# A change to a kernel

A Trainium2 kernel in raw Bass. Each change is traced through the code before it is run; then its result is given, and at the end why.

## The inputs

From the reference program:

~~~python
kernel_name = 'mk_audio_tower_d1_tok_audfeat512_r4_d1231c'
~~~

The reference program's inputs, by name, type and shape:

~~~text
x: float32 [32, 256, 128]
L0_tok_W: float32 [640, 128]
L0_tok_b: float32 [128]
L0_attn_w_qkv: float32 [128, 384]
L0_attn_w_out: float32 [128, 128]
L0_attn_b_out: float32 [128]
L0_attn_gamma: float32 [128]
L0_attn_beta: float32 [128]
L0_ffn_Wr: float32 [128, 8]
L0_ffn_br: float32 [8]
L0_ffn_W1: float32 [8, 128, 128]
L0_ffn_b1: float32 [8, 128]
L0_ffn_W2: float32 [8, 128, 128]
L0_ffn_b2: float32 [8, 128]
~~~

## The kernel

This version passes the check below. Parts that the changes do not touch are left out, as marked.

~~~python
from contextlib import ExitStack
import concourse.bass as bass
from concourse import mybir
F32 = mybir.dt.float32
BF16 = mybir.dt.bfloat16
I32 = mybir.dt.int32
ALU = mybir.AluOpType
ACT = mybir.ActivationFunctionType
AX = mybir.AxisListType
EPS = 1e-5
HEADS = 8
NEG = -1e30
UNROLL = 4
def build(nc, x, tok_w, tok_b, w_qkv, w_out, b_out, gamma, beta, w_r, b_r, w_1, b_1, w_2, b_2, out):
    NB, TIN, D = x.shape
    TAPS = tok_w.shape[0] // D
    T = TIN - TAPS + 1
    HALF = T // 2
    HD = D // HEADS
    E = w_r.shape[1]
    TOKENS = NB * T
    TRI = 3 * HALF
    REC = 2 * D + 2
    GATE, IDCOL = 2 * D, 2 * D + 1
    BIN = 64 * 128
    TILES = TOKENS // 128 + E - 1
# ... lines 27 to 32 stand in the diff
    LAST = 7
    assert TOKENS % 128 == 0 and T % 2 == 0 and TOKENS + 128 <= BIN and D == 128 and E == 8
    bins = nc.dram_tensor("bins", [E * BIN + 128, REC], F32, kind="Internal").ap()
    splits = nc.dram_tensor("splits", [2, 2 * PARTS, 128, T], BF16, kind="Internal").ap()
    with ExitStack() as ctx:
        def sb(name, shape, dt=F32):
            return ctx.enter_context(nc.sbuf_tensor(name, shape, dt))
        def sem(name):
            return ctx.enter_context(nc.semaphore(name))
        tok_w_sb = sb("tok_w_sb", [128, TAPS, D])
        w_qkv_sb = sb("w_qkv_sb", [128, 3 * D])
        w_out_sb = sb("w_out_sb", [128, D])
        gamma_sb = sb("gamma_sb", [128, 1])
        beta_sb = sb("beta_sb", [128, 1])
        tok_b_sb = sb("tok_b_sb", [128, D])
        b_out_sb = sb("b_out_sb", [1, D])
        w_r_sb = sb("w_r_sb", [128, D])
# ... lines 50 to 63 left out
        ident_bf = sb("ident_bf", [128, 128], BF16)
        causal = sb("causal", [128, 2, HALF], BF16)
        before = sb("before", [128, HALF], BF16)
        ones_bf = sb("ones_bf", [128, HALF], BF16)
# ... lines 68 to 76 left out
        next_slot = sb("next_slot", [128, E])
        blank = sb("blank", [128, REC])
        xt = sb("xt", [128, 4, 2, D])
        xT = sb("xT", [128, 2, TIN])
        h = sb("h", [128, 2, 2, D])
        stats = sb("stats", [128, 2, 6])
        mv = sb("mv", [128, 2, 2, 2])
        var_e = sb("var_e", [128, 4])
        rstd = sb("rstd", [128, 2, 4])
        one_r = sb("one_r", [128, 2])
        neg_m = sb("neg_m", [128, 2])
        neg_mr = sb("neg_mr", [128, 2])
        base_h = sb("base_h", [128, 2, D])
        base = sb("base", [128, NB, 2, D])
        z = sb("z", [128, 2, 2, D])
        zT = sb("zT", [128, 2, T])
        qk = sb("qk", [128, 2, 2, T])
        rest = sb("rest", [128, 2, 2, T])
        parts = sb("parts", [128, 2, 2 * PARTS, T], BF16)
# ... lines 96 to 101 stand in the diff
        nmax_parts = sb("nmax_parts", [128, 2, 2, PARTS, HEADS], BF16)
        nmaxT = sb("nmaxT", [PARTS * HEADS, 2, T], BF16)
        P = sb("P", [128, HEADS, TRI])
        oT = sb("oT", [128, 2, T])
        rsum = sb("rsum", [128, 16])
        cn = sb("cn", [128, 2, 2, D])
        cT = sb("cT", [128, 2, T])
        rec = sb("rec", [128, 4, 2, REC])
        stats2 = sb("stats2", [128, 2, 6])
        mv2 = sb("mv2", [128, 2, 2, 2])
        var2_e = sb("var2_e", [128, 2])
        rstd2 = sb("rstd2", [128, 2, 2])
        neg_m2 = sb("neg_m2", [128, 2])
        neg_mz2 = sb("neg_mz2", [128, 2, 2])
        z3T = sb("z3T", [128, 2, T])
        lmax = sb("lmax", [128, 2])
# ... lines 118 to 123 left out
        pos = sb("pos", [128, 2, E])
# ... lines 125 to 135 left out
        count_i = sb("count_i", [1, E], I32)
        tiles_i = sb("tiles_i", [1, E], I32)
        tiles_f = sb("tiles_f", [1, E])
        skip = sb("skip", [1, E])
        tiles_end = sb("tiles_end", [1, E])
        one_e = sb("one_e", [1, E])
        tile_no_i = sb("tile_no_i", [1, TILES], I32)
        tile_no = sb("tile_no", [1, TILES])
        passed = sb("passed", [1, TILES, E])
        skipped = sb("skipped", [1, TILES, E])
        expert_f = sb("expert_f", [1, TILES])
        start_f = sb("start_f", [1, TILES])
        row_f = sb("row_f", [1, TILES])
        row_i = sb("row_i", [1, TILES], I32)
        expert_i = sb("expert_i", [1, TILES], I32)
        tail_i = sb("tail_i", [1, E], I32)
# ... lines 152 to 158 stand in the diff
        s_setup = sem("s_setup")
        x_in = [sem(f"x_in{n}") for n in range(4)]
        xT_ps, xT_sb = sem("xT_ps"), sem("xT_sb")
        conv_ps, h_sb, st1, mv_sb = sem("conv_ps"), sem("h_sb"), sem("st1"), sem("mv_sb")
        pool_var, pool_rstd, pool_sc, base_part, base_sb = (sem(n) for n in ("pool_var", "pool_rstd", "pool_sc", "base_part", "base_sb"))
        z_sb, zT_ps, zT_sb = sem("z_sb"), sem("zT_ps"), sem("zT_sb")
        qk_ps, qk_sb, v_ps, v_sb = sem("qk_ps"), sem("qk_sb"), sem("v_ps"), sem("v_sb")
        part1, rest1, part2, part3 = sem("part1"), sem("rest1"), sem("part2"), sem("part3")
        split_out = [sem(f"split_out{n}") for n in range(2)]
        third_out = [sem(f"third_out{n}") for n in range(2)]
        stack_in = [sem(f"stack_in{n}") for n in range(2)]
        nat_ps, max_sb = sem("nat_ps"), sem("max_sb")
        nm_sb, nmp1, nmr1, nmp2, nmp3 = (sem(n) for n in ("nm_sb", "nmp1", "nmr1", "nmp2", "nmp3"))
        nmT_ps, nmT_sb = sem("nmT_ps"), sem("nmT_sb")
        max_in = [sem(f"max_in{n}") for n in range(2)]
        trn_ps, exp_sb, sel_sb, av_ps = sem("trn_ps"), sem("exp_sb"), sem("sel_sb"), sem("av_ps")
        oT_sb, o_ps, rsum_sb, cn_sb = sem("oT_sb"), sem("o_ps"), sem("rsum_sb"), sem("cn_sb")
        cT_ps, cT_sb, proj_ps, h2_sb = sem("cT_ps"), sem("cT_sb"), sem("proj_ps"), sem("h2_sb")
# ... lines 177 to 180 left out
        rank_ps, pos_sb, slots_moved, own_sb, slotf_sb, slot_sb = (sem(n) for n in ("rank_ps", "pos_sb", "slots_moved", "own_sb", "slotf_sb", "slot_sb"))
# ... lines 182 to 196 left out
        class Row:
# ... lines 198 to 201 left out
            def lag(self, d):
                return Row(self.k, self.r - d, self.unroll)
            def live(self, rows=NB):
                return not isinstance(self.k, int) or 0 <= self.n < rows
        def wait_apart(eng):
            eng.sem_inc(passed_waits, 1)
        def wait(eng, s, b, per=1, upto=None, rows=NB):
            upto = per if upto is None else upto
            if isinstance(b.k, int):
                n, upto = (b.n, upto) if b.n < rows else (rows - 1, per)
                if per * n + upto > 0:
                    eng.wait_ge(s, per * n + upto)
            else:
                eng.wait_ge(s, b.k * (per * b.unroll) + (per * b.r + upto))
                if eng is nc.sync:
                    wait_apart(eng)
        def wait_dma(eng, ring, b, dmas=1, rows=NB):
            m = len(ring)
            if isinstance(b.k, int):
# ... lines 221 to 228 left out
        def bass_diag(a):
            return bass.AP(a.tensor, a.offset, [list(a.ap[0]), [T, 2], [1, HALF]])
# ... lines 231 to 243 left out
        def pipeline_b(eng, step, upto, lag=0, table=None, max_val=0):
# ... lines 245 to 247 left out
            def steps(k, first, at, count):
                values = []
                for j in range(count):
                    t = Row(k, first + j - lag, RING)
                    if table is not None and j % GROUP == 0 and (first + j < TILES or not isinstance(k, int)):
                        values += load_values(eng, table, at + j, min(GROUP, TILES - first - j) if isinstance(k, int) else GROUP,
                                              max_val)
                    if t.live(TILES + upto):
# ... lines 256 to 259 left out
            steps(0, rest, rest, TILES + upto - rest)
        def fill_tails(eng, first):
            eng.wait_ge(s_tail, 1)
            for e in range(first, E, 2):
                end = eng.value_load(tail_i[0:1, e:e + 1], min_val=e * BIN, max_val=e * BIN + TOKENS)
                eng.dma_start(bins[bass.ds(end, 128), :], blank[:]).then_inc(tail_in, 16)
        block = ctx.enter_context(nc.Block())
        @block.sync
        def _(sp):
# ... lines 269 to 291 left out
            def step(i):
# ... lines 293 to 304 left out
                if b.live():
                    wait(sp, nmT_sb, b)
                    wait(sp, trn_ps, b.lag(4), per=HEADS)
                    sp.dma_start(Q[ROWS:MROWS, b.r % 4], nmaxT[:, b.r % 2, :]).then_inc(max_in[b.r % 2], 16)
                b = i.lag(1)
                if b.live():
                    d, c = b.r % 2, b.r % 4
                    wait(sp, trn_ps, b.lag(4), per=HEADS)
                    for n, (operand, first_row, where, other) in enumerate(STACKS):
# ... lines 314 to 317 left out
                        rows = bass.AP(splits.tensor, splits[d, where].offset,
                                       [[HEADS * T, HD], [other * 128 * T, 2], [1, HEADS * T]])
                        sp.dma_start((Q, K)[operand][first_row:first_row + 2 * HD, c].rearrange("p h t -> p (h t)"),
                                     rows).then_inc(stack_in[d], 16)
                if isinstance(i.k, int) and 0 <= i.n - 5 < len(later_loads):
                    dst, src = later_loads[i.n - 5]
                    sp.dma_start(dst, src).then_inc(loads, 16)
                if isinstance(i.k, int) and i.n == 4:
# ... lines 326 to 329 left out
            def step_b(t, row):
                if isinstance(t.k, int) and t.n == 0:
# ... lines 332 to 336 left out
                if not (isinstance(b.k, int) and b.n < 0):
                    wait_dma(sp, y_out, b, rows=TILES)
                sp.dma_start(tile_in[:, t.r % RING, :], bins[bass.ds(row * 128, 128), :]).then_inc(t_in[t.r % RING], 16)
            pipeline_b(sp, step_b, upto=0, table=row_i, max_val=PAD_TILE)
            for n in range(Y_RING):
                sp.wait_ge(y_out[n], 16 * len(range(n, TILES, Y_RING)))
        @block.gpsimd
        def _(pool):
            g = nc.gpsimd
            chain = [0]
            def link(ins):
                chain[0] += 1
                ins.then_inc(s_chain, 1)
                pool.wait_ge(s_chain, chain[0])
            link(g.memset(ident[:], 1.0))
            link(g.affine_select(out=ident[:], in_=ident[:], compare_op=ALU.is_equal, fill=0.0, base=0,
                                 pattern=[[-1, 128]], channel_multiplier=1))
            g.tensor_copy(ident_bf[:], ident[:]).then_inc(s_ident, 1)
            g.memset(causal[:], 0.0)
            g.memset(ones_bf[:], 1.0)
            g.memset(neg_half[:], -0.5)
            g.memset(one_e[:], 1.0)
# ... lines 359 to 364 stand in the diff
            link(g.iota(iota_i[:, E:2 * E], [[-1, E]], base=E, channel_multiplier=0))
            link(g.iota(token_i[:], [[HALF, 2]], base=0, channel_multiplier=1))
            link(g.iota(tile_no_i[:], [[1, TILES]], base=0, channel_multiplier=0))
            link(g.iota(iota_b[:], [[BIN, E]], base=-127, channel_multiplier=0))
            link(g.tensor_copy(bin_start[:], iota_b[:]))
            link(g.tensor_copy(next_slot[:], iota_i[:, 0:E]))
            link(g.tensor_copy(rank_weight[:], iota_i[:, E:2 * E]))
            link(g.tensor_copy(token[:], token_i[:]))
            g.tensor_copy(tile_no[:], tile_no_i[:]).then_inc(s_const, 1)
            pool.wait_ge(s_const, 1)
            def keep_causal(b, hd):
                wait(pool, exp_sb, b, per=HEADS, upto=hd + 1)
                wait_apart(pool)
                v = P[0:HALF, hd, :]
                diag = bass_diag(v)
                g.affine_select(out=diag, in_=diag, compare_op=ALU.is_ge, fill=0.0, base=0,
                                pattern=[[0, 2], [1, HALF]], channel_multiplier=-1).then_inc(sel_sb, 1)
            def norm_factors(b):
                c = b.r % 2
                wait(pool, mv_sb, b)
                wait(pool, z_sb, b.lag(2), per=2)
                wait(pool, base_part, b.lag(1), per=2)
                wait_apart(pool)
                g.tensor_scalar(var_e[0:HALF, 0:2], mv[0:HALF, c, :, 1], 1.0, EPS, ALU.mult, ALU.add)
                g.tensor_scalar(neg_m[0:HALF], mv[0:HALF, c, :, 0], -1.0, 0.0, ALU.mult, ALU.add)
                g.tensor_scalar(var_e[0:HALF, 2:4], mv[0:HALF, c, :, 1], 1.0 + EPS, EPS * EPS, ALU.mult,
                                ALU.add).then_inc(pool_var, 1)
# ... lines 392 to 395 left out
                g.tensor_scalar(one_r[0:HALF], rstd[0:HALF, c, 0:2], 1.0, 1.0, ALU.mult, ALU.add).then_inc(pool_sc, 1)
            def add_bias(b):
                wait(pool, base_part, b, per=2)
                if isinstance(b.k, int) and b.n == 0:
                    pool.wait_ge(s_setup, 1)
                g.tensor_tensor(base[0:HALF, b.ap, :, :].rearrange("p a c u -> p (a c u)"),
                                base_h[0:HALF].rearrange("p c u -> p (c u)"),
                                o_bias[0:HALF].rearrange("p c u -> p (c u)"), ALU.add).then_inc(base_sb, 1)
            def norm_factor2(b):
                c = b.r % 2
                wait(pool, mv2_sb, b)
                wait(pool, z3_sb, b.lag(2), per=2)
                wait_apart(pool)
                g.tensor_scalar(neg_m2[0:HALF], mv2[0:HALF, c, :, 0], -1.0, 0.0, ALU.mult, ALU.add)
                g.tensor_scalar(var2_e[0:HALF], mv2[0:HALF, c, :, 1], 1.0, EPS, ALU.mult, ALU.add).then_inc(pool_var2, 1)
# ... lines 411 to 414 left out
            def scatter(b, n):
                c = b.r % 4
                if n == 0:
# ... lines 418 to 420 left out
                    wait(pool, z3_sb, b, per=2)
# ... lines 422 to 425 left out
            def step(i):
                b, r, q = i.lag(4), i.lag(6), i.lag(7)
                for hd in range(HEADS):
# ... lines 429 to 449 left out
            pipeline_b(pool, step_b, upto=3, lag=3)
        @block.scalar
        def _(act):
            a = nc.scalar
            def exp_scores(b, hd):
                wait(act, trn_ps, b, per=HEADS, upto=hd + 1)
                wait(act, av_ps, b.lag(1), per=HEADS, upto=hd + 1)
                a.activation(P[0:HALF, hd, :], ps[0:HALF, TRN + hd % 2, 0:TRI], ACT.Exp).then_inc(exp_sb, 1)
            def xT_copy(b):
                wait(act, xT_ps, b)
                wait(act, conv_ps, b.lag(2))
                a.copy(xT[:, b.r % 2, :], ps[:, M0, 0:TIN]).then_inc(xT_sb, 1)
            def zT_copy(b):
                wait(act, zT_ps, b)
                wait(act, v_ps, b.lag(2))
                a.copy(zT[:, b.r % 2, :], ps[:, M1, 0:T]).then_inc(zT_sb, 1)
            def qk_copy(b):
                c = b.r % 2
                if isinstance(b.k, int) and b.n == 0:
                    act.wait_ge(s_setup, 1)
# ... lines 470 to 476 stand in the diff
                a.copy(split(c, 0), qk[:, c]).then_inc(part1, 1)
            def second_parts(b):
                wait(act, rest1, b)
                a.copy(split(b.r % 2, 1), rest[:, b.r % 2]).then_inc(part2, 1)
            def v_copy(b):
                wait(act, v_ps, b)
                wait(act, av_ps, b.lag(4), per=HEADS)
                a.copy(V[0:HALF, b.r % 4, :, :, 0:HD].rearrange("p c h d -> p (c h) d"),
                       ps[0:HALF, M0, 0:2 * D].rearrange("p (c d) -> p c d", d=HD)).then_inc(v_sb, 1)
            def nmaxT_copy(b):
                wait(act, nmT_ps, b)
                wait_dma(act, max_in, b.lag(2))
                a.copy(nmaxT[:, b.r % 2, :], ps[0:PARTS * HEADS, MID, 0:T // 2 + 0].bitcast(BF16)[:, 0:T]).then_inc(nmT_sb, 1)
            def oT_copy(b):
                wait(act, av_ps, b, per=HEADS)
                wait(act, o_ps, b.lag(1))
                a.copy(oT[:], ps[:, AV, 0:2 * T].rearrange("p (c t) -> p c t", c=2)).then_inc(oT_sb, 1)
            def cT_copy(b):
                wait(act, cT_ps, b)
                wait(act, proj_ps, b.lag(2))
                a.copy(cT[:, b.r % 2, :], ps[:, M0, 0:T]).then_inc(cT_sb, 1)
            def z3T_copy(b):
                wait(act, z3T_ps, b)
                wait(act, lg_ps, b.lag(2))
                a.copy(z3T[:, b.r % 2, :], ps[:, M0, 0:T]).then_inc(z3T_sb, 1)
            def residual(b):
# ... lines 503 to 505 left out
                for n in range(2):
                    a.activation(base_h[0:HALF, n], h[0:HALF, c, n], ACT.Identity, bias=neg_mr[0:HALF, n:n + 1],
                                 scale=one_r[0:HALF, n:n + 1]).then_inc(base_part, 1)
            def normalise2(b):
                c = b.r % 2
                wait(act, rstd2_sb, b)
                for n in range(2):
                    a.activation(rec[0:HALF, b.r % 4, n, 0:D], rec[0:HALF, b.r % 4, n, D:2 * D], ACT.Identity,
# ... lines 514 to 518 left out
            act.wait_ge(s_ident, 1)
            a.copy(one_col[:], ident[:, 0:1])
            xT_copy(Row(0, 0))
            def step(i):
                s, b, u, r = i.lag(3), i.lag(4), i.lag(5), i.lag(6)
                for hd in range(HEADS):
# ... lines 525 to 553 left out
            fill_tails(act, 1)
            act.wait_ge(b1T_sb, 1)
            def step_b(t):
                if t.live(TILES):
                    wait(act, tT_ps, t, rows=TILES)
                    wait(act, hid_ps, t.lag(2), rows=TILES)
                    a.copy(tT[:, t.r % 2, :], ps[:, 0 + t.r % 2, 0:128]).then_inc(tT_sb, 1)
                b = t.lag(1)
                if b.live(TILES):
                    wait(act, hid_ps, b, rows=TILES)
                    wait(act, y_ps, b.lag(2), rows=TILES)
                    a.activation(hidT[:, b.r % 2, :], ps[:, 2 + b.r % 2, 0:128], ACT.Relu,
                                 bias=expert[:, b.r % 4, 3 * D:W_COLS]).then_inc(hid_sb, 1)
            pipeline_b(act, step_b, upto=1)
        @block.vector
        def _(dve):
# ... lines 570 to 579 stand in the diff
            for n in range(2):
                v.tensor_copy(w_raw[:, n, :].rearrange("p (d h) -> p d h", h=HEADS),
                              w_qkv_sb[:, n * D:(n + 1) * D].rearrange("p (h d) -> p d h", h=HEADS)).then_inc(s_setup_pe, 1)
            scale = float(HD) ** -0.5
            v.tensor_scalar(gamma_q[:], gamma_sb[:], scale, None, ALU.mult).then_inc(s_setup_pe, 1)
            dve.wait_ge(s_setup_pe, 3)
            v.tensor_scalar(w_q[:], w_raw[:, 0, :], gamma_q[:, 0:1], None, ALU.mult)
            v.tensor_scalar(w_k[:], w_raw[:, 1, :], gamma_sb[:, 0:1], None, ALU.mult)
            v.tensor_scalar(w_v[:], w_qkv_sb[:, 2 * D:3 * D], gamma_sb[:, 0:1], None, ALU.mult)
            dve.wait_ge(tokeniser_in, 32)
            def fold_biases():
                dve.wait_ge(s_ptail, 1)
                v.tensor_scalar(qk_bias[:, 0:1], ps[:, 4, 0:1], scale, None, ALU.mult)
                v.tensor_copy(qk_bias[:, 1:2], ps[:, 4, 1:2])
                v.tensor_copy(v_bias[:], ps[:, 4, 2:3]).then_inc(s_setup_pe, 1)
                dve.wait_ge(s_ptail, 2)
                v.tensor_tensor(o_bias_row[:], ps[0:1, 5, 0:D], b_out_sb[:], ALU.add).then_inc(s_setup_pe, 1)
                dve.wait_ge(s_ptail, 3)
                v.tensor_copy(o_bias[:, 0, :], ps[:, 4, 0:D])
                v.tensor_copy(o_bias[:, 1, :], ps[:, 4, 0:D]).then_inc(s_setup, 1)
# ... lines 600 to 608 stand in the diff
                v.tensor_copy(nmax[0:HALF, 0, :], nmax3[0:HALF, c, :, 0])
                v.tensor_tensor(nmax[0:HALF, 1, :], nmax3[0:HALF, c, :, 1], nmax3[0:HALF, c, :, 2], ALU.min).then_inc(nm_sb, 1)
            def max_part0(b):
                wait(dve, nm_sb, b)
                wait(dve, nmT_ps, b.lag(2))
                v.tensor_copy(nmax_parts[0:HALF, b.r % 2, :, 0, :], nmax[0:HALF]).then_inc(nmp1, 1)
            def max_rest(b):
                wait(dve, nmp1, b)
                v.tensor_tensor(nmax_rest[0:HALF], nmax[0:HALF], nmax_parts[0:HALF, b.r % 2, :, 0, :], ALU.subtract).then_inc(nmr1, 1)
            def max_part1(b):
                wait(dve, nmr1, b)
                v.tensor_copy(nmax_parts[0:HALF, b.r % 2, :, 1, :], nmax_rest[0:HALF]).then_inc(nmp2, 1)
            def max_part2(b):
                wait(dve, nmp2, b)
                v.tensor_tensor(nmax_parts[0:HALF, b.r % 2, :, 2, :], nmax_rest[0:HALF], nmax_parts[0:HALF, b.r % 2, :, 1, :],
                                ALU.subtract).then_inc(nmp3, 1)
            def third_parts(b):
# ... lines 626 to 629 left out
            def first_rest(b):
# ... lines 631 to 633 left out
                v.tensor_tensor(rest[:, c], qk[:, c], split(c, 0), ALU.subtract).then_inc(rest1, 1)
            def tokens(b):
                wait(dve, conv_ps, b)
                wait(dve, base_part, b.lag(2), per=2)
                v.tensor_tensor(h[0:HALF, b.r % 2], ps[0:HALF, M1, 0:2 * D].rearrange("p (c u) -> p c u", c=2),
                                tok_b_sb[0:HALF, None, :].to_broadcast([HALF, 2, D]), ALU.add).then_inc(h_sb, 1)
# ... lines 640 to 643 left out
            def token_moments(b):
                c = b.r % 2
                wait(dve, st1, b, per=2)
# ... lines 647 to 656 left out
            def prob_sums(b):
                wait(dve, o_ps, b)
                o = ps[0:HALF, MID, :].rearrange("p (g c) -> p g c", c=32)
                v.reciprocal(rsum[0:HALF], o[:, :, HD]).then_inc(rsum_sb, 1)
            def divide(b):
                wait(dve, rsum_sb, b)
                wait(dve, cT_ps, b.lag(2))
                o = ps[0:HALF, MID, :].rearrange("p (g c) -> p g c", c=32)
                v.tensor_tensor(cn[0:HALF, b.r % 2].rearrange("p c (h d) -> p (c h) d", d=HD), o[:, :, 0:HD],
                                rsum[0:HALF, :, None].to_broadcast([HALF, 16, HD]), ALU.mult).then_inc(cn_sb, 1)
            def residual(b):
# ... lines 668 to 670 left out
                v.tensor_tensor(rec[0:HALF, b.r % 4, :, D:2 * D], ps[0:HALF, M0, 0:2 * D].rearrange("p (c u) -> p c u", c=2),
                                base[0:HALF, b.ap, :, :].rearrange("p a c u -> p (a c) u"), ALU.add).then_inc(h2_sb, 1)
            def residual_stats(b):
                wait(dve, h2_sb, b)
                for n in range(2):
                    v.bn_stats(stats2[0:HALF, n, :], rec[0:HALF, b.r % 4, n, D:2 * D]).then_inc(st2, 1)
            def residual_moments(b):
                c = b.r % 2
                wait(dve, st2, b, per=2)
# ... lines 680 to 682 left out
            def logit_bias(b):
                wait(dve, lg_ps, b)
                v.tensor_tensor(lg[0:HALF], ps[0:HALF, M1, 0:2 * D].rearrange("p (c u) -> p c u", c=2)[:, :, 0:E],
                                b_r_sb[0:HALF, None, :].to_broadcast([HALF, 2, E]), ALU.add).then_inc(lg_sb, 1)
            def logit_max(b):
                wait(dve, lg_sb, b)
                v.tensor_reduce(lmax[0:HALF], lg[0:HALF], AX.X, ALU.max).then_inc(lmax_sb, 1)
# ... lines 690 to 699 left out
            def first_hit(b):
                wait(dve, hit_sb, b)
                v.tensor_reduce(first[0:HALF], hit[0:HALF], AX.X, ALU.max).then_inc(first_sb, 1)
            def one_expert(b):
                wait(dve, first_sb, b)
                wait(dve, rank_ps, b.lag(2))
                v.tensor_tensor(onehot[0:HALF, b.r % 2], hit[0:HALF], first[0:HALF, :, None].to_broadcast([HALF, 2, E]),
                                ALU.is_equal).then_inc(onehot_sb, 1)
            def record_id(b):
                v.tensor_copy(rec[0:HALF, b.r % 4, :, IDCOL].bitcast(I32), token[0:HALF]).then_inc(id_sb, 1)
                v.tensor_scalar(token[0:HALF], token[0:HALF], float(T), None, ALU.add).then_inc(token_moved, 1)
            def exp_sum(b):
                wait(dve, lexp_sb, b)
                v.tensor_reduce(lsum[0:HALF], lexp[0:HALF, b.r % 2], AX.X, ALU.add).then_inc(lsum_sb, 1)
            def record_gate(b):
                wait(dve, lsum_sb, b)
                v.reciprocal(rec[0:HALF, b.r % 4, :, GATE], lsum[0:HALF]).then_inc(gate_sb, 1)
# ... lines 717 to 727 stand in the diff
                v.tensor_reduce(slot_f[0:HALF], pos_own[0:HALF], AX.X, ALU.add).then_inc(slotf_sb, 1)
            def slot_number(b):
                wait(dve, slotf_sb, b)
                v.tensor_copy(slot[0:HALF, b.r % 4, :], slot_f[0:HALF]).then_inc(slot_sb, 1)
            def step(i):
                j, n, u, r, q = i.lag(1), i.lag(2), i.lag(5), i.lag(6), i.lag(7)
                def turn(*work):
# ... lines 735 to 748 stand in the diff
                     (record_gate, r), (max_rest, n), (first_rest, i), (max_part1, n))
                turn((max_part2, n))
            pipeline(dve, step)
            chain = [0]
            def link(ins):
                chain[0] += 1
                ins.then_inc(s_plan2, 1)
                dve.wait_ge(s_plan2, chain[0])
            dve.wait_ge(slots_moved, NB)
            v.tensor_copy(tail_i[:], next_slot[0:1]).then_inc(s_tail, 1)
            link(v.tensor_tensor(count_i[:], next_slot[0:1], bin_start[0:1], ALU.subtract))
            link(v.tensor_scalar(tiles_i[:], count_i[:], 7, None, ALU.logical_shift_right))
            link(v.tensor_copy(tiles_f[:], tiles_i[:]))
            link(v.tensor_tensor_scan(tiles_end[:], one_e[:], tiles_f[:], 0.0, ALU.mult, ALU.add))
            v.tensor_scalar(skip[:], tiles_f[:], -1.0, float(BIN // 128), ALU.mult, ALU.add)
            link(v.tensor_tensor(passed[:], tiles_end[:, None, :].to_broadcast([1, TILES, E]),
                                 tile_no[:, :, None].to_broadcast([1, TILES, E]), ALU.is_le))
            link(v.tensor_tensor(skipped[:], passed[:], skip[:, None, :].to_broadcast([1, TILES, E]), ALU.mult))
            link(v.tensor_reduce(start_f[:], skipped[:], AX.X, ALU.add))
            link(v.tensor_tensor(row_f[:], tile_no[:], start_f[:], ALU.add))
            v.tensor_scalar(row_i[:], row_f[:], float(PAD_TILE), None, ALU.min).then_inc(s_plan, 1)
            link(v.tensor_reduce(expert_f[:], passed[:], AX.X, ALU.add))
# ... lines 771 to 775 left out
            def step_b(t, e=None):
# ... lines 777 to 780 left out
                if b.live(TILES):
                    wait(dve, y_ps, b, rows=TILES)
                    wait(dve, y_sb, b.lag(2), rows=TILES)
                    v.tensor_tensor(y_part[:, b.r % 2, :], ps[:, 6 + b.r % 2, 0:D],
                                    expert[:, b.r % 4, 2 * D:3 * D], ALU.add).then_inc(y_half, 1)
                b = t.lag(4)
                if b.live(TILES):
                    wait(dve, y_half, b, rows=TILES)
                    u = b.lag(Y_RING)
                    if not (isinstance(u.k, int) and u.n < 0):
                        wait_dma(dve, y_out, u, rows=TILES)
                    v.scalar_tensor_tensor(y[:, b.r % Y_RING, :], y_part[:, b.r % 2, :], tile_in[:, b.r % RING, GATE:GATE + 1],
                                           tile_in[:, b.r % RING, D:2 * D], ALU.mult, ALU.add).then_inc(y_sb, 1)
            pipeline_b(dve, step_b, upto=4, table=expert_i, max_val=E - 1)
        @block.tensor
        def _(pe):
            mm, tp = nc.tensor.matmul, nc.tensor.transpose
            def fold_biases():
                pe.wait_ge(loads, 16 * 7)
                pe.wait_ge(s_setup_pe, 3)
                pe.wait_ge(s_const, 1)
                mm(ps[:, 4, 0:1], w_raw[:, 0, :], beta_sb[:], start=True, stop=True)
                mm(ps[:, 4, 1:2], w_raw[:, 1, :], beta_sb[:], start=True, stop=True)
                mm(ps[:, 4, 2:3], w_qkv_sb[:, 2 * D:3 * D], beta_sb[:], start=True, stop=True).then_inc(s_ptail, 1)
                pe.wait_ge(s_setup_pe, 4)
                mm(ps[0:1, 5, 0:D], v_bias[:], w_out_sb[:], start=True, stop=True).then_inc(s_ptail, 1)
                pe.wait_ge(s_setup_pe, 5)
                mm(ps[:, 4, 0:D], ones_row[:], o_bias_row[:], start=True, stop=True).then_inc(s_ptail, 1)
                pe.wait_ge(s_setup, 1)
            def x_transpose(b):
                wait_dma(pe, x_in, b)
                wait(pe, v_sb, b.lag(2))
                wait(pe, z3T_sb, b.lag(7))
                for n in range(2):
                    last = tp(ps[:, M0, n * 128:(n + 1) * 128], xt[:, b.r % 4, n, :], ident[:])
                last.then_inc(xT_ps, 1)
# ... lines 817 to 823 stand in the diff
                if n == 1:
                    last.then_inc(conv_ps, 1)
            def z_transpose(b):
                wait(pe, z_sb, b, per=2)
                wait(pe, lg_sb, b.lag(6))
                for n in range(2):
                    last = tp(ps[:, M1, n * HALF:(n + 1) * HALF], z[0:HALF, b.r % 2, n, :], ident[0:HALF, 0:HALF])
# ... lines 831 to 840 stand in the diff
                    last = mm(ps[0:HALF, M0, n * D:(n + 1) * D], zT[:, b.r % 2, n * HALF:(n + 1) * HALF], w_v[:],
                              start=True, stop=True)
                last.then_inc(v_ps, 1)
            def scores(b, hd):
                if hd == 0:
                    wait_dma(pe, stack_in, b, dmas=len(STACKS))
                c, bank = b.r % 4, NAT + hd % 2
# ... lines 848 to 857 stand in the diff
                c, bank = b.r % 4, TRN + hd % 2
                wait(pe, exp_sb, b, per=HEADS, upto=hd - 1)
                mm(ps[0:HALF, bank, 0:T], K[0:MROWS, c, hd, 0:HALF], Q[0:MROWS, c, hd, :], start=True, stop=True,
                   skip_group_check=True)
                mm(ps[0:HALF, bank, T:TRI], K[0:MROWS, c, hd, HALF:T], Q[0:MROWS, c, hd, HALF:T], start=False, stop=True,
                   skip_group_check=True).then_inc(trn_ps, 1)
            def values(b, hd):
                if hd == 0:
                    wait(pe, oT_sb, b.lag(1))
                    wait(pe, v_sb, b)
                wait(pe, sel_sb, b, per=HEADS, upto=hd + 1)
                c, s, j = b.r % 4, hd // 4, 32 * (hd % 4)
                mm(ps[j:j + 32, AV, s * T:(s + 1) * T], V[0:HALF, c, 0, hd, :], P[0:HALF, hd, 0:T], start=True, stop=False,
                   skip_group_check=True)
                mm(ps[j:j + 32, AV, s * T + HALF:(s + 1) * T], V[0:HALF, c, 1, hd, :], P[0:HALF, hd, T:TRI],
# ... lines 873 to 879 stand in the diff
                    last = tp(ps[0:PARTS * HEADS, MID, n * HALF // 2:(n + 1) * HALF // 2].bitcast(BF16),
                              nmax_parts[0:HALF, b.r % 2, n].rearrange("p s h -> p (s h)"), ident_bf[0:HALF, 0:HALF])
                last.then_inc(nmT_ps, 1)
# ... lines 883 to 889 stand in the diff
                                  oT[:, s, n * HALF:(n + 1) * HALF], ident[:])
                last.then_inc(o_ps, 1)
            def c_transpose(b):
                wait(pe, cn_sb, b)
                wait(pe, xT_sb, b.lag(-6))
                wait(pe, z3T_sb, b.lag(1))
                for n in range(2):
                    last = tp(ps[:, M0, n * HALF:(n + 1) * HALF], cn[0:HALF, b.r % 2, n, :], ident[0:HALF, 0:HALF])
                last.then_inc(cT_ps, 1)
            def project_out(b):
                wait(pe, cT_sb, b)
                for n in range(2):
                    last = mm(ps[0:HALF, M0, n * D:(n + 1) * D], cT[:, b.r % 2, n * HALF:(n + 1) * HALF], w_out_sb[:],
                              start=True, stop=True)
# ... lines 904 to 909 stand in the diff
                    last = tp(ps[:, M0, n * HALF:(n + 1) * HALF], rec[0:HALF, b.r % 4, n, 0:D], ident[0:HALF, 0:HALF])
                last.then_inc(z3T_ps, 1)
            def logits(b):
                wait(pe, z3T_sb, b)
                wait(pe, h_sb, b.lag(-6))
                for n in range(2):
                    last = mm(ps[0:HALF, M1, n * D:(n + 1) * D], z3T[:, b.r % 2, n * HALF:(n + 1) * HALF], w_r_sb[:],
                              start=True, stop=True)
# ... lines 918 to 938 stand in the diff
                    if n.live():
                        scores(n, hd)
                    if hd == 0 and i.live():
                        conv(i, 0)
                    if hd == 1:
                        if i.live():
                            conv(i, 1)
                        if s.live():
                            max_transpose(s)
                        if isinstance(i.k, int) and i.n == 0:
                            fold_biases()
                    if hd == 2 and j.live():
                        project_v(j)
                    if hd == 3:
                        if r.live():
                            z3_transpose(r)
                        if u.live():
                            heads_transpose(u)
                    if hd == 4:
                        if i.lag(-1).live():
                            x_transpose(i.lag(-1))
                        if r.live():
                            logits(r)
                    if hd == 5 and u.live():
                        c_transpose(u)
                    if hd == 6 and i.live():
                        z_transpose(i)
                    if hd < 2:
                        if u.live():
# ... lines 968 to 980 stand in the diff
            pe.wait_ge(b1T_sb, 1)
            def step_b(t):
                if t.live(TILES):
                    wait_dma(pe, t_in, t, rows=TILES)
                    wait(pe, tT_sb, t.lag(2), rows=TILES)
                    tp(ps[:, 0 + t.r % 2, 0:128], tile_in[:, t.r % RING, 0:D], ident[:]).then_inc(tT_ps, 1)
                b = t.lag(1)
                if b.live(TILES):
                    c = b.r % 2
                    wait(pe, expert_sb, b, rows=TILES)
                    wait(pe, tT_sb, b, rows=TILES)
                    wait(pe, hid_sb, b.lag(2), rows=TILES)
                    mm(ps[:, 2 + c, 0:128], expert[:, b.r % 4, 0:D], tT[:, c, :], start=True, stop=True).then_inc(hid_ps, 1)
                b = t.lag(2)
                if b.live(TILES):
                    c = b.r % 2
                    wait(pe, hid_sb, b, rows=TILES)
                    wait(pe, y_half, b.lag(2), rows=TILES)
                    mm(ps[:, 6 + c, 0:D], hidT[:, c, :], expert[:, b.r % 4, D:2 * D], start=True, stop=True).then_inc(y_ps, 1)
            pipeline_b(pe, step_b, upto=2)
# ... lines 1001 to 1020 left out
~~~

## The check

Each version is built for the chip and then run in the instruction-level simulator with its race detector on. The run must end, and the outputs must be finite and agree with the reference within bounds. A version can fail by a data race, a semaphore race, a deadlock, NaN or inf, wrong values, a read of memory that it has not written, or a refusal by the build. The simulator fills memory that was never written with NaN and refuses most reads of bytes that still belong to an earlier tile.

## Change 1, to the kernel above

~~~diff
--- before.py
+++ after.py
@@ -27,6 +27,7 @@
     PAD_TILE = E * BIN // 128
     NO_TOKEN = 1 << 20
     PARTS = 3
+    DVE_MASKED = (0, 1, 6, 7)
     ROWS = 6 * HD
     STACKS = [(0, 0, 1, 1), (1, 0, 3, 0), (0, 2 * HD, 1, 1), (1, 2 * HD, 4, 0), (0, 4 * HD, 0, 2), (1, 4 * HD, 3, 2)]
     MROWS = ROWS + PARTS
@@ -96,6 +97,8 @@
         Q = sb("Q", [128, 4, HEADS, T], BF16)
         K = sb("K", [128, 4, HEADS, T], BF16)
         V = sb("V", [128, 4, 2, HEADS, 32])
+        mask = sb("mask", [128, 3, HALF])
+        masked = sb("masked", [128, TRI])
         nmax3 = sb("nmax3", [128, 2, HEADS, 3])
         nmax = sb("nmax", [128, 2, HEADS])
         nmax_rest = sb("nmax_rest", [128, 2, HEADS])
@@ -152,7 +155,7 @@
         ps = ctx.enter_context(nc.psum_tensor("ps", [128, 8, 512], F32))
         NAT, TRN, AV, MID, M0, M1 = 0, 2, 4, 5, 6, 7
         loads, tokeniser_in = sem("loads"), sem("tokeniser_in")
-        s_ident, s_fill = sem("s_ident"), sem("s_fill")
+        s_ident, s_fill, s_mask = sem("s_ident"), sem("s_fill"), sem("s_mask")
         s_const = sem("s_const")
         s_chain = sem("s_chain")
         s_setup_pe = sem("s_setup_pe")
@@ -359,6 +362,11 @@
             link(g.memset(before[:], 1.0))
             link(g.affine_select(out=causal[:], in_=causal[:], compare_op=ALU.is_ge, fill=NEG, base=0,
                             pattern=[[0, 2], [-1, HALF]], channel_multiplier=1))
+            g.memset(mask[:], 0.0).then_inc(s_mask, 1)
+            pool.wait_ge(s_mask, 1)
+            for n in (0, 2):
+                g.affine_select(out=mask[:, n], in_=mask[:, n], compare_op=ALU.is_ge, fill=NEG, base=0,
+                                pattern=[[-1, HALF]], channel_multiplier=1)
             link(g.affine_select(out=before[:], in_=before[:], compare_op=ALU.is_gt, fill=0.0, base=0,
                             pattern=[[1, HALF]], channel_multiplier=-1))
             link(g.iota(iota_i[:, 0:E], [[BIN, E]], base=0, channel_multiplier=0))
@@ -470,7 +478,7 @@
                 wait(act, qk_ps, b)
                 wait(act, rest1, b.lag(2))
                 for n in range(2):
-                    a.activation(qk[:, c, n, :], ps[:, M1, n * T:(n + 1) * T], ACT.Identity,
+                    a.activation(qk[:, c, n, :], ps[:, MID, n * T:(n + 1) * T], ACT.Identity,
                                  bias=qk_bias[:, n:n + 1]).then_inc(qk_sb, 1)
                 wait(act, qk_sb, b, per=2)
                 wait_dma(act, split_out, b.lag(2), dmas=2)
@@ -570,10 +578,10 @@
             v = nc.vector
             v.memset(ones_row[:], 1.0).then_inc(s_fill, 1)
             v.memset(V[:], 0.0).then_inc(s_fill, 1)
-            v.memset(K[ROWS:MROWS], 1.0).then_inc(s_fill, 1)
             v.memset(w_r_sb[:, E:D], 0.0).then_inc(s_fill, 1)
             v.memset(blank[:, 0:IDCOL], 0.0).then_inc(s_fill, 1)
             v.memset(blank[:, IDCOL:REC].bitcast(I32), NO_TOKEN).then_inc(s_fill, 1)
+            v.memset(nmax3[:], -3.0 * NEG).then_inc(s_fill, 1)
             dve.wait_ge(s_fill, 6)
             v.memset(V[:, :, :, :, HD:HD + 1], 1.0).then_inc(s_fill, 1)
             dve.wait_ge(loads, 16 * 7)
@@ -600,9 +608,18 @@
                 dve.wait_ge(s_const, 1)
             def row_max(b, hd):
                 wait(dve, nat_ps, b, per=HEADS, upto=hd + 1)
-                v.tensor_reduce(nmax3[0:HALF, b.r % 2, hd, :],
-                                ps[0:HALF, NAT + hd % 2, 0:TRI].rearrange("p (c s) -> p c s", c=3),
-                                AX.X, ALU.max, negate=True).then_inc(max_sb, 1)
+                if hd not in DVE_MASKED:
+                    v.tensor_reduce(nmax3[0:HALF, b.r % 2, hd, :],
+                                    ps[0:HALF, NAT + hd % 2, 0:TRI].rearrange("p (c s) -> p c s", c=3),
+                                    AX.X, ALU.max, negate=True).then_inc(max_sb, 1)
+                    return
+                wait(dve, max_sb, b, per=HEADS, upto=hd)
+                wait_apart(dve)
+                for n, (start, end) in enumerate(((0, HALF), (HALF, TRI))):
+                    last = v.tensor_tensor_reduce(masked[0:HALF, start:end], ps[0:HALF, NAT + hd % 2, start:end],
+                                                  mask[0:HALF].rearrange("p c s -> p (c s)")[:, start:end],
+                                                  -1.0, -3.0 * NEG, ALU.add, ALU.min, nmax3[0:HALF, b.r % 2, hd, n:n + 1])
+                last.then_inc(max_sb, 1)
             def negate_max(b):
                 c = b.r % 2
                 wait(dve, max_sb, b, per=HEADS)
@@ -717,11 +734,11 @@
             def positions(b):
                 wait(dve, rank_ps, b)
                 wait(dve, slots_moved, b.lag(1))
-                v.tensor_tensor(pos[0:HALF], ps[0:HALF, MID, 0:2 * E].rearrange("p (c e) -> p c e", e=E),
+                v.tensor_tensor(pos[0:HALF], ps[0:HALF, M0, 0:2 * E].rearrange("p (c e) -> p c e", e=E),
                                 next_slot[0:HALF, None, :].to_broadcast([HALF, 2, E]), ALU.add).then_inc(pos_sb, 1)
             def own_position(b):
                 wait(dve, pos_sb, b)
-                v.tensor_tensor(next_slot[0:HALF], ps[0:HALF, MID, 2 * E:3 * E], next_slot[0:HALF], ALU.add).then_inc(slots_moved, 1)
+                v.tensor_tensor(next_slot[0:HALF], ps[0:HALF, M0, 2 * E:3 * E], next_slot[0:HALF], ALU.add).then_inc(slots_moved, 1)
                 v.tensor_tensor(pos_own[0:HALF], pos[0:HALF], onehot[0:HALF, b.r % 2], ALU.mult).then_inc(own_sb, 1)
             def slot_sum(b):
                 wait(dve, own_sb, b)
@@ -735,14 +752,16 @@
                     for stage, b, *rest_of in work:
                         if b.live():
                             stage(b, *rest_of)
-                turn((positions, q), (own_position, q), (row_max, n, 0), (slot_sum, q), (third_parts, j))
-                turn((row_max, n, 1), (slot_number, q))
+                turn((row_max, n, 0), (positions, q), (third_parts, j), (own_position, q))
+                turn((slot_sum, q), (row_max, n, 1), (slot_number, q))
                 turn((tokens, i), (row_max, n, 2), (token_stats, i), (token_moments, i))
                 if isinstance(i.k, int) and i.n == 0:
                     fold_biases()
                 turn((row_max, n, 3))
                 turn((prob_sums, u), (divide, u), (row_max, n, 4), (logit_bias, r), (normalise, i, 0), (logit_max, r),
                      (normalise, i, 1), (logit_diff, r))
+                if isinstance(i.k, int) and i.n < 2:
+                    v.memset(K[ROWS:MROWS, 2 * i.n:2 * i.n + 2], 1.0).then_inc(s_fill, 1)
                 turn((row_max, n, 5), (hits, r), (record_id, r))
                 turn((first_hit, r), (row_max, n, 6), (one_expert, r), (exp_sum, r))
                 turn((residual, u), (row_max, n, 7), (residual_stats, u), (negate_max, n), (residual_moments, u), (max_part0, n),
@@ -817,7 +836,7 @@
             def conv(b, n):
                 if n == 0:
                     wait(pe, xT_sb, b)
-                    wait(pe, qk_sb, b.lag(1), per=2)
+                    wait(pe, zT_sb, b.lag(1))
                 for k in range(TAPS):
                     last = mm(ps[0:HALF, M1, n * D:(n + 1) * D], xT[:, b.r % 2, n * HALF + k:(n + 1) * HALF + k],
                               tok_w_sb[:, k, :], start=(k == 0), stop=(k == TAPS - 1))
@@ -831,10 +850,14 @@
                 last.then_inc(zT_ps, 1)
             def project_qk(b):
                 wait(pe, zT_sb, b)
+                wait(pe, cn_sb, b.lag(5))
+                wait(pe, nmT_sb, b.lag(3))
+                wait(pe, qk_sb, b.lag(1), per=2)
                 for n, w in enumerate((w_q, w_k)):
-                    last = mm(ps[:, M1, n * T:(n + 1) * T], w[:], zT[:, b.r % 2, :], start=True, stop=True)
+                    last = mm(ps[:, MID, n * T:(n + 1) * T], w[:], zT[:, b.r % 2, :], start=True, stop=True)
                 last.then_inc(qk_ps, 1)
             def project_v(b):
+                wait(pe, slots_moved, b.lag(6))
                 wait(pe, h2_sb, b.lag(5))
                 wait(pe, xT_sb, b.lag(-1))
                 for n in range(2):
@@ -848,10 +871,13 @@
                 wait(pe, max_sb, b, per=HEADS, upto=hd - 1)
                 mm(ps[0:HALF, bank, 0:HALF], Q[0:ROWS, c, hd, 0:HALF], K[0:ROWS, c, hd, 0:HALF], start=True, stop=False,
                    skip_group_check=True)
-                mm(ps[0:HALF, bank, HALF:TRI], Q[0:ROWS, c, hd, HALF:T], K[0:ROWS, c, hd, :], start=False, stop=False,
-                   skip_group_check=True)
-                mm(bass_diag(ps[0:HALF, bank, 0:TRI]), ident_bf[0:HALF, 0:HALF], causal[0:HALF], start=False, stop=True,
-                   skip_group_check=True).then_inc(nat_ps, 1)
+                last = mm(ps[0:HALF, bank, HALF:TRI], Q[0:ROWS, c, hd, HALF:T], K[0:ROWS, c, hd, :], start=False,
+                          stop=hd in DVE_MASKED, skip_group_check=True)
+                if hd in DVE_MASKED:
+                    last.then_inc(nat_ps, 1)
+                else:
+                    mm(bass_diag(ps[0:HALF, bank, 0:TRI]), ident_bf[0:HALF, 0:HALF], causal[0:HALF], start=False, stop=True,
+                       skip_group_check=True).then_inc(nat_ps, 1)
             def scores_T(b, hd):
                 if hd == 0:
                     wait_dma(pe, max_in, b)
@@ -873,7 +899,7 @@
                    start=False, stop=True, skip_group_check=True).then_inc(av_ps, 1)
             def max_transpose(b):
                 wait(pe, nmp3, b)
-                wait(pe, slots_moved, b.lag(4))
+                wait(pe, qk_sb, b.lag(-2), per=2)
                 wait(pe, cn_sb, b.lag(3))
                 wait(pe, nmT_sb, b.lag(1))
                 for n in range(2):
@@ -883,7 +909,7 @@
             def heads_transpose(b):
                 wait(pe, oT_sb, b)
                 wait(pe, nmT_sb, b.lag(-2))
-                wait(pe, slots_moved, b.lag(2))
+                wait(pe, cn_sb, b.lag(1))
                 for n in range(2):
                     for s in range(2):
                         last = tp(ps[0:HALF, MID, (2 * n + s) * 128:(2 * n + s + 1) * 128],
@@ -904,6 +930,7 @@
                 last.then_inc(proj_ps, 1)
             def z3_transpose(b):
                 wait(pe, z3_sb, b, per=2)
+                wait(pe, slots_moved, b.lag(1))
                 wait(pe, v_sb, b.lag(-5))
                 wait(pe, h2_sb, b)
                 for n in range(2):
@@ -918,21 +945,20 @@
                 last.then_inc(lg_ps, 1)
             def ranks(b):
                 wait(pe, onehot_sb, b)
-                wait(pe, cn_sb, b.lag(-1))
-                wait(pe, slots_moved, b.lag(1))
+                wait(pe, h2_sb, b.lag(-1))
                 oh = onehot[0:HALF, b.r % 2]
-                mm(ps[0:HALF, MID, 0:2 * E], before[0:HALF], oh.rearrange("p c e -> p (c e)"), start=True, stop=False,
+                mm(ps[0:HALF, M0, 0:2 * E], before[0:HALF], oh.rearrange("p c e -> p (c e)"), start=True, stop=False,
                    skip_group_check=True)
-                mm(ps[0:HALF, MID, E:2 * E], ones_bf[0:HALF], oh[:, 0, :], start=False, stop=True, skip_group_check=True)
-                for n in range(2):
-                    last = mm(ps[0:HALF, MID, 2 * E:3 * E], ones_bf[0:HALF], oh[:, n, :], start=False, stop=(n == 1),
+                mm(ps[0:HALF, M0, E:2 * E], ones_bf[0:HALF], oh[:, 0, :], start=False, stop=True, skip_group_check=True)
+                for n in range(2):
+                    last = mm(ps[0:HALF, M0, 2 * E:3 * E], ones_bf[0:HALF], oh[:, n, :], start=False, stop=(n == 1),
                               skip_group_check=True)
                 last.then_inc(rank_ps, 1)
             pe.wait_ge(s_ident, 1)
             x_transpose(Row(0, 0))
             pe.wait_ge(tokeniser_in, 32)
             def step(i):
-                j, n, s, b, u, r = i.lag(1), i.lag(2), i.lag(3), i.lag(4), i.lag(5), i.lag(6)
+                j, n, s, b, u, r, q = i.lag(1), i.lag(2), i.lag(3), i.lag(4), i.lag(5), i.lag(6), i.lag(7)
                 for hd in range(HEADS):
                     if b.live():
                         scores_T(b, hd)
@@ -968,13 +994,13 @@
                             values(u, hd + 6)
                     elif b.live():
                         values(b, hd - 2)
+                    if hd == 0 and q.live():
+                        ranks(q)
                     if hd == 6:
                         if u.live():
                             project_out(u)
                         if i.live():
                             project_qk(i)
-                    if hd == 7 and r.live():
-                        ranks(r)
             pipeline(pe, step)
             pe.wait_ge(loads, 16 * 11)
             tp(ps[:, 0, 0:E], b_1_rows[:], ident[0:E, 0:E]).then_inc(b1T_ps, 1)
~~~

### Trace

1. Hunks in order.
   - DVE_MASKED = (0,1,6,7).
   - New SBUF `mask` [128,3,HALF] and `masked` [128,TRI].
   - New semaphore s_mask.
   - Pool fills mask.
   - qk_copy reads MID (bank 5) instead of M1 (7).
   - Setup: the K memset is removed and an nmax3 memset added.
   - row_max uses `tensor_tensor_reduce` for the four heads.
   - positions and own_position read M0 (6) instead of MID.
   - DVE turns are reordered, and K rows are filled in steps 0 and 1.
   - conv waits on zT_sb.
   - project_qk writes MID with three new waits; project_v waits on slots_moved.
   - scores drops the causal matmul for masked heads.
   - max_transpose, heads_transpose and z3_transpose change waits.
   - ranks writes M0 and runs at hd 0 on q = i-7.

2. mask. Pool runs `g.memset(mask[:], 0.0).then_inc(s_mask, 1)`, waits for 1, then runs two affine_selects on slots 0 and 2. These write disjoint slots. With pattern -1 and multiplier 1, p-s>=0 keeps 0 and all else becomes NEG; slot 1 stays 0. Does DVE see them finished? The later s_const increment sits on a Pool instruction. The Trainium skill states GpSimd is strict FIFO per Q7 core, and an instruction completes only when all eight cores are done, so that increment covers the selects. DVE runs `dve.wait_ge(s_const, 1)` in fold_biases at step 0; the first row_max is at step 2. Ordered.

3. s_fill. The old first six were ones_row, V, K, w_r, blank, blank; the new six are ones_row, V, w_r, blank, blank, nmax3. `wait_ge(s_fill, 6)` is still exact, V's ones column gives 7, and the K memsets give 8 and 9. Any wait for blank at 6 or 7 is still good, since blank now lands earlier.

4. K rows. Step 0 writes K[96:99, 0:2] and step 1 writes K[96:99, 2:4], so all four slots are filled; start partition 96 is a quadrant start. The first reader is scores_T(0) at PE step 4. PE has by then waited on max_sb from row_max at DVE step 2, queued behind both memsets on a strict FIFO engine. The stack DMAs write only K rows 0 to 95. No overlap.

5. Row maximum. Columns 0:HALF are first queries by first keys (diagonal); HALF:T second queries by first keys; T:TRI second by second (diagonal). mask slots 0,1,2 match. The operands are scale -1, initial 3e30, add, min, giving min(-(x+mask)), the negated maximum. One input is PSUM and one SBUF, which is legal for VectorE. The accumulator goes to nmax3 columns 0 and 1. Column 2 for heads 0,1,6,7 is never rewritten. Is it unwritten memory? No: the nmax3 memset put 3e30 there, and `ALU.min` with column 1 drops it. Other heads write all three columns.

6. masked reuse. Head 0 waits max_sb 8n, head 1 waits 8n+1, head 6 waits 8n+6, head 7 waits 8n+7, so the earlier writer has finished. For n=0, hd=0 the value is 0 and no wait is emitted. The two chunks are disjoint (0:HALF and HALF:TRI), and the increment is on the second.

7. scores. For masked heads the second matmul carries nat_ps, so still one per head. The first has start=True, clearing the bank's bits; the second overwrites its columns where bits are clear. Bank reuse waits max_sb upto hd-1, which covers head hd-2.

8. Bank MID at step i: max_transpose(i-3) at hd 1, heads_transpose(i-5) at hd 3, project_qk(i) at hd 6.
   - max_transpose waits qk_sb lag(-2) = i-1 with both increments, cn_sb i-6 and nmT i-4.
   - heads_transpose waits nmT lag(-2) = i-3.
   - project_qk waits cn_sb i-5, nmT i-3 and qk_sb i-1.
   - At step 0 fold_biases writes bank 5 and ends with `pe.wait_ge(s_setup, 1)` before project_qk(0).
   - At step 10: qk_sb 9, nmT 7, cn 5.
   - In the tail, rows past NB-1 clamp to NB-1, and max_transpose still waits for the last qk_copy.
   
   Every predecessor's reader is awaited.

9. Bank M0 at step i: ranks(i-7) hd 0, project_v(i-1) hd 2, z3_transpose(i-6) hd 3, x_transpose(i+1) hd 4, c_transpose(i-5) hd 5, project_out(i-5) hd 6.
   - ranks waits h2_sb lag(-1) = i-6, the reader of the preceding project_out.
   - project_v waits slots_moved lag(6) = i-7; own_position waits pos_sb first, so both reads of the bank are covered.
   - z3_transpose waits slots_moved i-7 and v_sb i-1.
   - x_transpose waits z3T i-6; c_transpose waits xT i+1 and z3T i-6.
   - At the last trip i = NB+6, the preceding M0 write is z3_transpose(NB-1) at NB+5. Is its reader awaited? logits(NB-1) waits z3T_sb on the same queue before that ranks.
   - Phase B writes bank 6 only after tiles load through s_plan, which DVE raises after slots_moved reaches NB.
   
   No open access remains.

10. Bank M1: conv(i), logits(i-6), z_transpose(i). conv now waits zT_sb i-1, whose transpose was the last M1 write, as qk has left. logits waits h_sb i; z_transpose waits lg_sb i-6. In the tail, logits follows h2_sb(i-6), which DVE issued after logit_bias(i-7). Ordered.

11. Deadlock. PE at hd 2 now waits on own_position(q). DVE reaches it after row_max(n,0) and positions(q), fed by scores and ranks at PE hd 0, and after third_parts(j). The waits of third_parts and the place of second_parts in the ACT step are left out. ACT can pass exp_scores heads 0 to 2 before project_v, but a v_copy(j) placed ahead of what third_parts needs would close a cycle. The printed lines show no such order. max_transpose's qk_sb wait is looser than the old one in conv at hd 0. heads_transpose already needed nmT before project_qk does, and divide(i-5) runs after hd 3 inputs only, so project_qk at hd 6 is reachable.

12. Accumulate flags. ranks starts with start=True in M0, clearing the bank bits for its quadrants; columns 2E:3E then overwrite and add the second half, as needed. project_qk uses two closed groups on disjoint columns. Added SBUF is about 3 KiB.

13. Weighing: no fault follows from the printed lines. The riskiest new access is ranks in M0, closed by `wait(pe, h2_sb, b.lag(-1))` before it and `wait(pe, slots_moved, b.lag(6))` after it. The remaining doubt is the unprinted ACT order around third_parts. The forecast is a pass.

Verdict before the run: it passes the check (chance of passing: 80 in 100).

### Result

The version passed the check.

## Why change 1 passed

A near version failed with a data race:

~~~text
PsumBankConflict: PSUM bank conflict (core 0): PE WRITE(ps) and the earlier DVE READ(ps) both use PSUM bank 6, partitions 0-31, and nothing orders them: the earlier instruction is DVE instruction #1761 and engine PE is only synchronized with DVE instructions through #1759.
Prior Instruction I-5744 : DVE TensorTensor wait:S[pos_sb]>=28 out=[dt.float32@next_slot_set:[[8, 126], [1, 8]]] in=[dt.float32@ps_set+3088:[[4096, 126], [1, 8]], dt.float32@next_slot_set:[[8, 126], [1, 8]]] op=AluOpType.add  update:S[slots_moved]++1
[cut]
~~~

From that version to this one:

~~~diff
--- before.py
+++ after.py
@@ -931,4 +931,5 @@
             def z3_transpose(b):
                 wait(pe, z3_sb, b, per=2)
+                wait(pe, slots_moved, b.lag(1))
                 wait(pe, v_sb, b.lag(-5))
                 wait(pe, h2_sb, b)
~~~

The weakest place is bank 6 (M0) in the drain trips. `ranks(q)` writes it at `hd == 0`, `own_position` reads it on DVE, and `z3_transpose(r)` writes it again at `hd == 3`. In a full trip `project_v(j)` lies between and waits for `slots_moved` of row i-7.

The message's 126 partitions give T = 252. The assert on TOKENS then forces NB = 32. At i = 33 `project_v` is already dead, but `scores(31, 3)` still waits for `row_max(31, 1)`, which DVE issues after `own_position(26)`. At i = 34 `scores` is dead too. Nothing then orders `z3_transpose(28)` behind `own_position(27)` except `wait(pe, slots_moved, b.lag(1))`, which asks for 28.

The near version lacks that line. Its message shows exactly this read: `wait:S[pos_sb]>=28` is row 27, and `ps_set+3088` is 6*512 + 16, the columns from `2 * E`. PE was synchronized only through DVE #1759, and the reader is #1761. The writer is named only as PE WRITE, but with `project_v` dead the next write of bank 6 on PE after `ranks(27)` is `z3_transpose(28)`, the stage that the one differing line mends.

The deciding rule is in the message and in the Trainium skill's PSUM page: two engines on one bank and quadrant need an order, whatever the columns.

The trace in hindsight. The forecast was right. Step 9 decided it. It lists "z3_transpose waits slots_moved i-7", which is the line the near version lacks. 

Step 9 tested the tail only at i = NB+6, however, and not i = 34, where `project_v` and `scores` are both dead and that wait stands alone. Step 13 then names the waits in `ranks` and `project_v` instead, so the closing reason covers full trips rather than the exposed one.

Step 11 left the ACT order around `third_parts` open on left-out lines; the pass settles that no deadlock occurs in the simulator. Step 3's remark on waits for `blank` also rested on unseen lines. The result on a chip is not run.

To carry over. When an accumulator moves to another PSUM bank in a software pipeline, list that bank's accesses again for each drain trip, dropping stages that are no longer live. Check that the next writer still waits for the last reader when the stage that carried the wait is gone.
